# A change to a kernel

A Trainium2 kernel in raw Bass. Each change is traced through the code before it is run; then its result is given, and at the end why.

## The inputs

From the reference program:

~~~python
kernel_name = 'mk_macaron_d1_jaxref_r4_0d79b4'
~~~

The reference program's inputs, by name, type and shape:

~~~text
L0_attn_x: float32 [8, 512, 256]
L0_attn_Wk: float32 [64, 256]
L0_attn_bk: float32 [64]
L0_attn_Wv: float32 [256, 256]
L0_attn_bv: float32 [256]
L0_attn_Wq: float32 [64, 256]
L0_attn_bq: float32 [64]
L0_attn_gamma: float32 [256]
L0_attn_beta: float32 [256]
L0_ffn_wqkv: float32 [2, 256, 1536]
L0_ffn_q_scale: float32 [2, 64]
L0_ffn_k_scale: float32 [2, 64]
L0_ffn_wo: float32 [2, 512, 256]
L0_ffn_ln_g: float32 [2, 256]
L0_ffn_ln_b: float32 [2, 256]
L0_ffn_w1: float32 [2, 256, 1364]
L0_ffn_b1: float32 [2, 1364]
L0_ffn_w2: float32 [2, 682, 256]
L0_ffn_b2: float32 [2, 256]
~~~

## The kernel

This version passes the check below. Parts that the changes do not touch are left out, as marked.

~~~python
import numpy as np
import concourse.bass as bass
from concourse import mybir
from contextlib import ExitStack
F32 = mybir.dt.float32
F32R = mybir.dt.float32r
BF16 = mybir.dt.bfloat16
ALU = mybir.AluOpType
ACT = mybir.ActivationFunctionType
AX = mybir.AxisListType
P = 128
B, N, D = 8, 512, 256
DEPTH, HEADS, DH = 2, 8, 64
INNER = HEADS * DH
WINDOW = 128
HID = int(D * 4 * 2 / 3)
DS = 64
NT = N // P
KT = D // P
PAIRS = HEADS // 2
MT = -(-HID // P)
# ... lines 22 to 24 left out
TTT_LR = 0.01
LN_EPS = 1e-5
LAYERS = 2 * DEPTH
PT_BANK = (4, 5, 3, 4)
# ... lines 29 to 34 stand in the diff
        def sb(name, shape, dt=F32):
            return ctx.enter_context(nc.sbuf_tensor(name, shape, dt))
        credits = {}
        def sem(name, credit=1):
            made = ctx.enter_context(nc.semaphore(name))
            credits[id(made)] = (made, credit)
            return made
        def at(which, count):
            value = count + credits[id(which)][1]
            return max(value, 1) if isinstance(value, int) else value
        HL = 2
        def under(name, words):
            with nc.sbuf_tensor(name, [P, words], F32) as made:
                return made
        Y = sb("Y", [P, B * NT, D])
# ... lines 50 to 56 stand in the diff
        b1 = sb("b1", [P, DEPTH, 2, MT])
# ... lines 58 to 62 left out
        m_hT = under("mid_hT", HL * KT * (N + 1))
        hT = sb("hT", [P, HL, KT * (N + 1)], F32R)
        sq = sb("sq", [P, 2, INNER])
        ssk = sb("ssk", [P, HEADS])
        ssq = sb("ssq", [P, HEADS])
        ssg = sb("ssg", [P, 2, HEADS])
# ... lines 69 to 78 stand in the diff
        nb = sb("nb", [P, HEADS])
# ... lines 80 to 83 left out
        m_oT = under("mid_oT", HL * PAIRS * P)
        oT = sb("oT", [P, HL, PAIRS, P], F32R)
        h2 = sb("h2", [P, NT, D])
        m_h2T = under("mid_h2T", HL * KT * (N + 1))
        h2T = sb("h2T", [P, HL, KT * (N + 1)], F32R)
# ... lines 89 to 91 left out
        rs = sb("rs", [P, 2, 5])
# ... lines 93 to 104 stand in the diff
        s_const = sem("constants_ready", 0)
# ... lines 106 to 118 left out
        w1_loaded, w2_loaded = sem("w1_loaded", 0), sem("w2_loaded", 0)
        qrot, krot = sem("qrot"), sem("krot")
        qt_ps, kt_ps = sem("qt_ps"), sem("kt_ps")
        qt_hi, qt_lo, kt_hi, kt_lo, v_sb = sem("qt_hi"), sem("qt_lo"), sem("kt_hi"), sem("kt_lo"), sem("v_sb")
# ... lines 123 to 137 left out
        h2t_hi, h2t_lo = sem("h2t_hi"), sem("h2t_lo")
# ... lines 139 to 144 stand in the diff
        DP = D // 2
        def columns(buf, part, lo, n):
            return buf[:, part, :].rearrange("p (k c) -> p k c", k=KT)[:, :, lo:lo + n]
        def shifted(buf, part, k, lo, n):
            return buf[:, part, k * N + lo:k * N + lo + n]
        def place(hd):
            return 4 * (hd // 4) + 2 * (hd % 2) + hd // 2 % 2
        def idx(L, b, t):
            return 4 * b + (32 * L + t)
# ... lines 154 to 161 left out
        def flat(ap, lo, n):
            names = "abcde"[:len(ap.shape) - 1]
            return ap.rearrange("p " + " ".join(names) + " -> p (" + " ".join(names) + ")")[:, lo:lo + n]
        def cut(ap, n):
            return ap.rearrange("p (a c) -> p a c", a=n)
        x_in = A["x"].rearrange("b (t p) d -> p b t d", p=P)
        x_out = A["out"].rearrange("b (t p) d -> p b t d", p=P)
        xw_loaded = [sem("xw0_loaded", 0), sem("xw1_loaded", 0)]
        xo_loaded, xo_mixed, xo_stored = sem("x_out_loaded", 0), sem("x_out_mixed"), sem("x_out_stored", 0)
        pair = range(2)
# ... lines 172 to 205 stand in the diff
            return ap.unsqueeze(1).to_broadcast([P, n, ap.shape[-1]])
        def msem(name):
            return sem("mid_" + name, 0)
        def msems(name):
            return [msem(f"{name}{i}") for i in pair]
        T_W = msem("constants")
        t_stored = [msems(f"x_stored{par}_") for par in range(2)]
        t_loaded = [msems(f"x_loaded{par}_") for par in range(2)]
        t_x, t_st, t_mv, t_va, t_rs, t_xz = (msem(k) for k in ("x", "stats", "moments", "var", "rstd", "x_and_z"))
        f_st, f_mv, f_va, f_rs = (msem("out_" + k) for k in ("stats", "moments", "var", "rstd"))
        t_h, t_zt_ps, t_zt = (msems(k) for k in ("h", "zT_ps", "zT"))
# ... lines 217 to 228 stand in the diff
        PIECES = (("wqkv", 1), ("wqkv", 0), ("wqkv", 2), ("wo", 0), ("w1", 0), ("w1", 1), ("w1", 2))
        W1_COLS = ((0, 512), (512, 1024), (1024, W1W))
        def piece_cols(name, j):
            return W1_COLS[j] if name == "w1" else (j * INNER, (j + 1) * INNER)
# ... lines 233 to 246 stand in the diff
            if name == "wo":
                return wo[:, part, :, :]
            lo, hi = piece_cols(name, j)
            return (wqkv if name == "wqkv" else w1)[:, :, part, lo:hi]
        raw_loaded = [sem(f"raw{i}_loaded", 0) for i in range(len(PIECES))]
        wp_hi, wp_lo = sem("piece_hi", 0), sem("piece_lo", 0)
# ... lines 253 to 261 left out
        def width(i):
            name, j, k = NEXT[i]
            lo, hi = piece_cols(name, j)
# ... lines 265 to 281 left out
        def _(e):
# ... lines 283 to 293 left out
            def load_wqkv(L):
# ... lines 295 to 297 left out
                for c, used in ((1, k_ps), (0, q_ps), (2, v_ps)):
                    e.wait_ge(used, at(used, 32 * L))
                    for k in range(KT):
                        e.dma_start(wqkv[:, k, :, c * INNER:(c + 1) * INNER].bitcast(F32), view[:, k, :, c, :]).then_inc(wqkv_loaded[c], 16)
                e.wait_ge(rotq, at(rotq, 32 * L))
                e.dma_start(rot[:, :, :, :].rearrange("p t f d -> p (t f d)"), rot_s[L % 2]).then_inc(rot_loaded, 16)
            def load_rest(L):
                dd = L % 2
                e.wait_ge(nx_stored, at(nx_stored, 16 * len(NEXT)))
                stats_moved(L - 1, B - 1)
                e.wait_ge(wo_ps, at(wo_ps, 32 * L))
# ... lines 309 to 319 stand in the diff
                name, j = PIECES[i]
                src = A[name][0].rearrange("(k p) n -> p k n", p=P)
                if name != "wo":
                    lo, hi = piece_cols(name, j)
                    src = src[:, :, lo:hi]
# ... lines 325 to 329 left out
            def load_next(i):
# ... lines 331 to 334 left out
                else:
                    lo, hi = piece_cols(name, j)
                    e.dma_start(next_part(i, 1), A[name][1, k * P:(k + 1) * P, lo:hi]).then_inc(nx_loaded, 16)
            def store_next(i):
# ... lines 339 to 342 left out
                else:
                    lo, hi = piece_cols(name, j)
# ... lines 345 to 354 left out
            def load_out(b):
                if b == 0:
                    for i in pair:
                        for par in range(2):
# ... lines 359 to 365 stand in the diff
            def load_mid(p, i):
                e.dma_start(x_mid[p % 2][i], x_in[:, 2 * p + i, :, :]).then_inc(t_loaded[p % 2][i], 16)
            def mid_entry(L, b):
                stats_moved(L, b)
                e.wait_ge(kt_ps, at(kt_ps, idx(L, b, NT - 1) + 1))
                e.wait_ge(qt_ps, at(qt_ps, idx(L, b, NT - 1) + 1))
# ... lines 372 to 388 left out
            def sequence(L, b, last=False):
# ... lines 390 to 396 left out
                if last and L + 1 < LAYERS:
                    load_wqkv(L + 1)
                move_stats(L, b, 2, st_moved[1])
# ... lines 400 to 406 stand in the diff
                    load_next(i)
                if L == LAYERS - 1 and last:
                    load_out(b)
                move_stats(L, b, 3, st_moved[1])
                if L % 2 and b == 0:
                    stats_moved(L, b)
                    load_w2(L)
# ... lines 414 to 425 stand in the diff
                    load_rest(L + 1)
                if L == LAYERS - 1 and b:
# ... lines 428 to 433 left out
            load_x(0)
# ... lines 435 to 440 stand in the diff
            mid_stage()
# ... lines 442 to 447 left out
        def _(e):
# ... lines 449 to 473 left out
            def XB(L, b, t):
                n, dd = idx(L, b, t), L % 2
                e.wait_ge(xa_done, at(xa_done, n + 1))
                e.wait_ge(xf_done, at(xf_done, n - 1))
                e.tensor_tensor(xb[:, t % 2, :], xt(Y, b, t), b2[:, dd, :], ALU.add).then_inc(xb_done, 1)
# ... lines 479 to 482 left out
            def LN(L, b, half):
# ... lines 484 to 489 stand in the diff
                    if prev:
                        XB(*prev, t)
# ... lines 492 to 494 left out
                        A1(*ahead, (L, b, 0) if t == 2 else None)
# ... lines 496 to 504 stand in the diff
                    e.wait_ge(late_const, at(late_const, LATE_CONST))
                for L in range(DEPTH * ps, DEPTH * ps + DEPTH):
                    first, last = L == DEPTH * ps, L == DEPTH * ps + DEPTH - 1
                    sequence(L, 0, None if first else (L - 1, B - 1), (L, 1))
                    for b in range(1, B - 1):
# ... lines 510 to 524 left out
            def out_rstd(p, i):
                k = 2 * p + i
                e.wait_ge(f_va, at(f_va, k + 1))
                if p:
                    e.wait_ge(s_ln, at(s_ln, 32 + 4 * (k - 1)))
                e.tensor_tensor(rs0[:, i, :], va0[:, i, :], small[:, 0:1].to_broadcast([P, NT]), ALU.pow).then_inc(f_rs, 1)
                e.wait_ge(f_rs, at(f_rs, 2 * k + 1))
                e.tensor_tensor(off2[:, i, :], rs0[:, i, :], neg2[:, i, :], ALU.mult).then_inc(f_rs, 1)
# ... lines 533 to 562 left out
            for p in range(B // 2):
# ... lines 564 to 569 stand in the diff
            def A0(L, b, t):
# ... lines 571 to 573 left out
                e.activation(columns(hT, 0, t * P, P), cut(bank[2][:, 0:D], KT), ACT.Copy).then_inc(ht_hi, 1)
            def A1(L, b, t):
# ... lines 576 to 581 left out
                e.activation(sq[:, 1, :], bank[1][:, :], ACT.Square).then_inc(sqq, 1)
                e.wait_ge(v_ps, at(v_ps, m + 1))
                e.wait_ge(pv_ps, at(pv_ps, m - 2))
                e.activation(v[:, t, :], bank[2][:, :], ACT.Copy).then_inc(v_sb, 1)
            def A2(L, b, t):
                m = idx(L, b, t)
                e.wait_ge(kt_ps, at(kt_ps, m + 1))
# ... lines 589 to 595 stand in the diff
                e.wait_ge(nb_done, at(nb_done, 4 * n + j + 1))
# ... lines 597 to 643 left out
            def G(L, b, half, i):
                job, mt = 6 * half + i, JOBS[i]
                if L < DEPTH and b == 0 and job == 0:
                    e.wait_ge(b1_step, at(b1_step, (2, 8)[L]))
                    e.wait_ge(wp_lo, at(wp_lo, len(PIECES)))
                e.wait_ge(w1_ps, at(w1_ps, 12 * b + (96 * L + job + 1)))
                e.wait_ge(u_done, at(u_done, 12 * b + (96 * L + job - 1)))
                if mt < MT - 1:
                    e.activation(gg[:, job % 2, :], bank[job % 4][:, 256:512], ACT.Gelu,
                                 bias=b1[:, L % 2, 1, mt:mt + 1]).then_inc(gelu_done, 1)
# ... lines 654 to 659 stand in the diff
                    ahead2 = (L, b, t + 2) if t < NT - 2 else nxt and (*nxt, t - 2)
# ... lines 661 to 676 left out
                e.wait_ge(st_done, at(st_done, idx(L, b, 3) + 1))
# ... lines 678 to 687 stand in the diff
                    if L == DEPTH and b == 1 and mt < NT:
# ... lines 689 to 694 stand in the diff
                    split_hi(1)
# ... lines 696 to 737 left out
            def mid_pair(p):
# ... lines 739 to 741 left out
                for f in range(2):
                    e.wait_ge(t_kq_ps, at(t_kq_ps, 2 * p + f + 1))
                    e.activation(kqT[:, f, :], bank[KQ_BANK[f]][:, :], ACT.Identity, bias=tv[:, 2 * KT + f:2 * KT + f + 1]).then_inc(t_kq, 1)
                e.wait_ge(t_kn_ps, at(t_kn_ps, p + 1))
                for i in pair:
                    m = e.activation(vk[i][:, :, D:D + DS], bank[KQ_BANK[0]][:, :].rearrange("p (c i d) -> p i c d", c=NT, i=2)[:, i, :, :], ACT.Copy)
                m.then_inc(t_kn, 1)
                for i in pair:
# ... lines 750 to 756 stand in the diff
                        e.wait_ge(t_p_ps[i], at(t_p_ps[i], (LV + 1) * p + l + 1))
                        e.activation(mx[i][rows, :, :].rearrange("p c k -> p (c k)"), bank[LP_BANK[i]][rows, 0:256], ACT.Copy).then_inc(t_p[i], 1)
                    if more and l in (3, 4):
                        mid_zT(p + 1, l - 3)
                for i in pair:
                    e.wait_ge(t_i_ps[i], at(t_i_ps[i], TI * p + TI))
                    e.activation(wholeT[i][0:64, :, 64:P], cut(bank[LUT_BANK[i]][0:64, 0:256], NT), ACT.Copy, scale=-1.0).then_inc(t_q[i], 1)
# ... lines 764 to 805 left out
        def _(e):
# ... lines 807 to 834 left out
            def A2(L, b, t, i):
                m = idx(L, b, t)
                src, added, done = ((kr, krot, kt_ps), (qr, qrot, qt_ps))[i]
                e.wait_ge(added, at(added, m + 1))
                for p in range(PAIRS):
                    mm = e.transpose(bank[i][:, p * P:(p + 1) * P], src[:, p * P:(p + 1) * P], ident[:, :])
                mm.then_inc(done, 1)
            def S(L, b, t, half, more):
                n = idx(L, b, t)
                banks = (2 * half, 2 * half + 1)
                slots = slice(0, 2) if t else slice(0, 1)
# ... lines 846 to 848 left out
                for j in banks:
# ... lines 850 to 853 left out
                    if t == 0:
                        e.wait_ge(u_done, at(u_done, 12 * b + (96 * L + j - 3)))
                for s_ in range(2):
                    p = 2 * half + s_
                    for i, (lq, lk) in enumerate(((0, 0), (0, 1), (1, 0))):
# ... lines 859 to 865 stand in the diff
                n = idx(L, b, t)
                bk = PT_BANK[j]
# ... lines 868 to 874 left out
                for g in range(2):
                    for w in range(2 if t else 1):
                        mm = e.transpose(bank[bk][:, (2 * g + w) * P:(2 * g + w + 1) * P],
# ... lines 878 to 920 left out
            def W1(L, b, half, i, more):
# ... lines 922 to 941 left out
                for g in range(2 if mt < MT - 1 else 1):
                    for k in range(KT):
                        mm = split_product(bank[job % 4][:, g * 256:(g + 1) * 256],
# ... lines 945 to 947 left out
            def beta():
                e.wait_ge(late_const, at(late_const, LATE_CONST))
                for i in range(4, len(PIECES)):
                    lo, hi = piece_cols(*PIECES[i])
                    e.wait_ge(raw_loaded[i], at(raw_loaded[i], 32 if i == 6 else 16))
                    for k in range(KT):
                        for c in range(lo // P, hi // P):
                            mm = e.matmul(bank[7][:, 12 * k + c:12 * k + c + 1], raw_w1(PIECES[i][1], k)[:, c * P - lo:c * P - lo + P],
                                          lnb[:, 0, k:k + 1], start=True, stop=True)
                mm.then_inc(beta_ps, 1)
            def next_beta(i, b):
                name, j, k = NEXT[i]
                if name == "w1":
                    lo, hi = piece_cols(name, j)
# ... lines 962 to 964 left out
                    for c in range((hi - lo) // P):
                        mm = e.matmul(bank[7][:, c:c + 1], next_part(i, 1)[:, c * P:c * P + P], lnb[:, 1, k:k + 1], start=True, stop=True)
# ... lines 967 to 998 stand in the diff
                        A1(*ahead)
# ... lines 1000 to 1027 left out
                for mt in range(MT):
                    W1(L, b, 1, mt, bool(nxt))
                    if mt == 1:
                        for i in next_pieces(L, b)[1:2]:
                            next_beta(i, b)
            def transformer(ps):
                if ps:
                    e.wait_ge(t_y, at(t_y, 2 * B))
                    e.wait_ge(s_zero, at(s_zero, 1))
                A0(DEPTH * ps, 0, 0)
                A1(DEPTH * ps, 0, 0)
                A0(DEPTH * ps, 0, 1)
                A2(DEPTH * ps, 0, 0, 0)
                A2(DEPTH * ps, 0, 0, 1)
                for L in range(DEPTH * ps, DEPTH * ps + DEPTH):
                    first, last = L == DEPTH * ps, L == DEPTH * ps + DEPTH - 1
                    sequence(L, 0, None if first else (L - 1, B - 1), (L, 1))
                    for b in range(1, B - 1):
# ... lines 1046 to 1052 stand in the diff
                e.wait_ge(t_h[i], at(t_h[i], p + 1))
                for k in range(KT):
                    if i:
                        e.wait_ge(t_zt[0], at(t_zt[0], 2 * p + k + 1))
                    elif p:
# ... lines 1058 to 1063 left out
            def mid_v(p, i):
                for c in range(NT):
                    bk = V_BANK[i][c // 2]
# ... lines 1067 to 1116 left out
            def mid_levels(p):
                for l in range(LV):
                    for i in pair:
                        if l == 0:
                            e.wait_ge(t_v[0], at(t_v[0], 2 * p + i + 1))
                        else:
                            e.wait_ge(t_m[i], at(t_m[i], (LV - 1) * p + l))
                        e.wait_ge(t_i[i], at(t_i[i], TI * p + (2 * l if l else 1)))
                        blocks(LP_BANK[i], 0, m_up[i][l % 2] if l else m_first[i], inv[i]).then_inc(t_p_ps[i], 1)
                    for i in pair:
                        e.wait_ge(t_p[i], at(t_p[i], (LV + 1) * p + l + 1))
# ... lines 1128 to 1134 stand in the diff
                        blocks(LUT_BANK[i], 0, mx[i], invT[i]).then_inc(t_i_ps[i], 1)
                    if p + 1 < B // 2 and l in (2, 3):
                        mid_zT(p + 1, l - 2)
                for i in pair:
                    e.wait_ge(t_i[i], at(t_i[i], TI * p + 2 * LV))
# ... lines 1140 to 1142 left out
                for i in pair:
                    e.wait_ge(t_p[i], at(t_p[i], (LV + 1) * p + LV + 1))
                    e.wait_ge(t_i[i], at(t_i[i], TI * p + TI))
                    for c in range(NT):
                        m = e.matmul(bank[LUT_BANK[i]][0:64, 64 * c:64 * c + 64], mx[i][64:P, c, :], wholeT[i][64:P, c, 64:P], start=True, stop=True)
                    m.then_inc(t_i_ps[i], 1)
            def mid_memory(p):
                more = p + 1 < B // 2
                def errors(c):
# ... lines 1152 to 1158 stand in the diff
                            e.wait_ge(t_tv, at(t_tv, 8 * p + n - 3))
                        e.matmul(bank[ERR_BANK[n % 4]][:, 0:w], wholeT[i][:, c, :], vk[i][:, c, 0:w], start=True, stop=True).then_inc(t_tv_ps, 1)
# ... lines 1161 to 1227 left out
        def _(e):
            def A0(L, b, t):
                m = idx(L, b, t)
                e.wait_ge(ht_hi, at(ht_hi, m + 1))
                e.tensor_tensor(columns(hT, 1, t * P, P), cut(bank[2][:, 0:D], KT), columns(hT, 0, t * P, P), ALU.subtract).then_inc(ht_lo, 1)
            def A1(L, b, t, LN_of=None):
# ... lines 1234 to 1236 left out
                if m == 0:
# ... lines 1238 to 1243 stand in the diff
                        (sqk, rotk, kr_step, ssk, ssk_done, guard_k), (sqq, rotq, qrot, ssq, ssq_done, guard_q))):
                    f = 2 * (1 - i)
# ... lines 1246 to 1252 stand in the diff
                    e.tensor_tensor(heads(t2[:, i, :]), heads(bank[i][:, :])[:, :, ::-1, :],
# ... lines 1254 to 1260 stand in the diff
            def A2(L, b, t):
                m = idx(L, b, t)
# ... lines 1263 to 1269 stand in the diff
                if j == 0:
# ... lines 1271 to 1317 left out
            def LN_apply(L, b, half, first=0, end=5):
# ... lines 1319 to 1323 left out
                for c, t, k in (((4, 1, 1),) if half else ()) + ((0, 2 * half, 0), (1, 2 * half + 1, 0), (2, 2 * half, 1), (3, 2 * half + 1, 1)):
                    if not first <= c < end:
                        continue
                    cols = slice(k * DP, (k + 1) * DP)
# ... lines 1328 to 1340 stand in the diff
                e.wait_ge(xb_done, at(xb_done, n + 1))
                e.tensor_tensor(xt(Y, b, t), bank[bk][:, 0:D], xb[:, t % 2, :], ALU.add).then_inc(xf_done, 1)
            def mix(b, t):
                e.wait_ge(xf_done, at(xf_done, idx(LAYERS - 1, b, t) + 1))
# ... lines 1345 to 1401 left out
            def sequence(L, b, prev, nxt):
                for t in range(NT):
# ... lines 1404 to 1436 left out
                    if prev:
                        W2(*prev, t)
# ... lines 1439 to 1442 left out
                for mt in range(MT):
# ... lines 1444 to 1455 stand in the diff
                    if L == LAYERS - 1 and b and mt < NT:
# ... lines 1457 to 1622 left out
    half = np.arange(0, DH, 2, dtype=f)
# ... lines 1624 to 1638 left out
    before = np.where(j[:, :WINDOW] < i, f(FAR), f(0))
# ... lines 1640 to 1651 left out
def layouts(I):
# ... lines 1653 to 1658 left out
    full = (MT - 1) * P
# ... lines 1660 to 1662 left out
    out["w1"][..., full + 64:full + 64 + REST] = w1[:, :, 1, full:]
# ... lines 1664 to 1669 stand in the diff
    out["lng"] = g["L0_ffn_ln_g"].reshape(DEPTH, KT, P).transpose(2, 0, 1)
    out["lnb"] = g["L0_ffn_ln_b"].reshape(DEPTH, KT, P).transpose(2, 0, 1)
    b1 = np.zeros((DEPTH, 2, MT * P), np.float32)
    b1[:, :, :HID] = g["L0_ffn_b1"].reshape(DEPTH, 2, HID)
    b1[:, 0, full + 64:full + 64 + REST] = b1[:, 1, full:HID]
# ... lines 1675 to 1692 left out
    A = {n: nc.dram_tensor("in_" + n, a.shape, mybir.dt.from_np(a.dtype), kind="ExternalInput").ap() for n, a in arrays.items()}
# ... lines 1694 to 1697 left out
~~~

## The check

Each version is built for the chip and then run in the instruction-level simulator with its race detector on. The run must end, and the outputs must be finite and agree with the reference within bounds. A version can fail by a data race, a semaphore race, a deadlock, NaN or inf, wrong values, a read of memory that it has not written, or a refusal by the build. The simulator fills memory that was never written with NaN and refuses most reads of bytes that still belong to an earlier tile. The race detector takes semaphore waits and drains, with what follows from them, as order. Queue order serves between TensorE's matmuls and transposes, except in the row-tile case below; on another engine it does not order a compute instruction's write after an earlier compute instruction's read, whatever the distance. It also counts as data races, when nothing orders them, two engines on one PSUM bank and 32-partition quadrant, reads included; two matmuls from different row tiles of one tiling mode into one bank and quadrant; and two Pool instructions in which different Q7 cores both read or both write the same 16 partitions, the cores being counted from each operand's start partition. A wait on an engine's compute instruction covers its earlier compute instructions. Most reads of SBUF or PSUM bytes last written under another tensor's name are refused, padding included.

## Change 1, to the kernel above

~~~diff
--- before.py
+++ after.py
@@ -29,6 +29,7 @@
 REST = HID - (MT - 1) * P
 W1W = HP + (MT - 1) * P
 JOBS = (MT - 1, *range(MT - 1))
+UNITS = 3 * (MT - 1) + 2
 def build(nc, A):
     ctx = ExitStack()
     with ctx:
@@ -50,7 +51,9 @@
         wqkv = sb("wqkv", [P, KT, HL, 3 * INNER], F32R)
         wo = sb("wo", [P, HL, PAIRS, D], F32R)
         w1 = sb("w1", [P, KT, HL, W1W], F32R)
-        w2 = sb("w2", [P, MT, D])
+        w2h = sb("w2h", [P, MT, D], F32R)
+        m_w2l = under("raw_w2", MT * D)
+        w2l = sb("w2l", [P, MT, D], F32R)
         rot = sb("rot", [P, NT, 4, DH])
         lng = sb("lng", [P, DEPTH, KT])
         lnb = sb("lnb", [P, DEPTH, KT])
@@ -69,10 +72,10 @@
         r = sb("r", [P, NT, 2, HEADS])
         t1 = sb("t1", [P, 2, INNER])
         t2 = sb("t2", [P, 2, INNER])
-        kqr = sb("kqr", [P, 2, INNER])
-        kr, qr = kqr[:, 0, :], kqr[:, 1, :]
-        m_qT = under("mid_qT", HL * PAIRS * 2 * P)
-        qT = sb("qT", [P, HL, PAIRS, 2, P], F32R)
+        kr, qr = t1[:, 0, :], t1[:, 1, :]
+        gg, ut = (t2[:, i, :].rearrange("p (a c) -> p a c", a=2) for i in range(2))
+        m_qT = under("mid_qT", HL * PAIRS * P)
+        qT = sb("qT", [P, HL, PAIRS, P], F32R)
         m_kT = under("mid_kT", HL * PAIRS * 2 * P)
         kT = sb("kT", [P, HL, PAIRS, 2, P], F32R)
         v = sb("v", [P, NT, INNER])
@@ -93,12 +96,15 @@
         warm = sb("warm", [P, 2])
         lead = sb("lead", [P, 2])
         pick = sb("pick", [P, P])
-        gg = sb("gg", [P, 2, 2 * P])
-        uT = sb("uT", [P, 2, MT, 2 * P])
+        m_uTh = under("mid_uTh", 2 * MT * 2 * P)
+        uTh = sb("uTh", [P, 2, MT, 2 * P], F32R)
+        m_uTl = under("mid_uTl", 2 * (MT - 1) * 2 * P)
+        uTl = sb("uTl", [P, 2, MT - 1, 2 * P], F32R)
         xb = sb("xb", [P, 2, D])
         rot_s = nc.dram_tensor("rot_scaled", (DEPTH, P, NT * 4 * DH), F32).ap()
         wqkv_s = nc.dram_tensor("wqkv_split", (DEPTH, P, KT * HL * 3 * INNER), F32).ap()
         wo_s = nc.dram_tensor("wo_split", (DEPTH, P, HL * PAIRS * D), F32).ap()
+        w2_s = nc.dram_tensor("w2_split", (DEPTH, HL, P, MT * D), F32).ap()
         w1_s = nc.dram_tensor("w1_split", (DEPTH, P, KT * HL * W1W), F32).ap()
         bank = [ctx.enter_context(nc.psum_tensor(f"bank{i}", [P, 512], F32)) for i in range(8)]
         s_w = sem("weights_loaded", 0)
@@ -139,6 +145,8 @@
         w1_ps = sem("w1_ps", 12)
         gelu_done = sem("gelu_done")
         u_done = sem("u_done", 3)
+        u_hi, u_lo, u_rest = sem("u_hi"), sem("u_lo"), sem("u_rest", 0)
+        w2_hi, w2_lo, w2_stored = sem("w2_hi", 0), sem("w2_lo", 0), sem("w2_stored", 0)
         w2_ps = sem("w2_ps", 4)
         xb_done = sem("xb_done")
         xf_done = sem("xf_done", 4)
@@ -172,34 +180,32 @@
         LV = 5
         TI = 2 * LV + 1
         ROWS = (slice(0, 64), slice(64, P))
-        x_mid = [[cut(ap, NT) for ap in (flat(kqr[:, :, :], 0, 1024), flat(t2[:, :, :], 0, 1024))],
+        x_mid = [[cut(ap, NT) for ap in (flat(t1[:, :, :], 0, 1024), flat(sq[:, :, :], 0, 1024))],
                  [cut(ap, NT) for ap in (flat(pT[:, :, :, :], 1024, 1024), flat(h2[:, :, :], 0, 1024))]]
         hn = [cut(flat(pr[:, :, :], 1024 * i, 1024), NT) for i in pair]
-        z_T = [cut(m_qT[:, 1024 * i:1024 * i + 1024], KT) for i in pair]
-        kqT = cut(flat(t1[:, :, :], 0, 1024), 2)
-        vk = [cut(m[:, 0:NT * (D + DS)], NT) for m in (m_hT, m_h2T)]
-        err = [cut(flat(uT[:, :, :, :], 1280 * i, NT * (D + DS)), NT) for i in pair]
-        step = flat(uT[:, :, :, :], 2560, 512)
+        z_T = [cut(m[:, 0:1024], KT) for m in (m_qT, m_hT)]
+        kqT = cut(m_h2T[:, 0:1024], 2)
+        vk = [cut(m_uTl[:, 1280 * i:1280 * i + NT * (D + DS)], NT) for i in pair]
+        err = [cut(m_uTh[:, 1280 * i:1280 * i + NT * (D + DS)], NT) for i in pair]
+        step = m_uTh[:, 2560:3072]
         a_up = [cut(flat(h[:, :, :], 512 * i, N), NT) for i in pair]
-        state = cut(m_h2T[:, 1280:1280 + 3 * D], 3)
+        state = cut(m_h2T[:, 1024:1024 + 3 * D], 3)
         n_up = [cut(flat(pT[:, :, :, :], 256 * i, NT * 64), NT) for i in pair]
         n_quad = [cut(flat(pT[:, :, :, :], 512 + 256 * i, NT * 64), NT) for i in pair]
         start = [m.rearrange("p (c f k) -> p c f k", c=NT, f=3) for m in (m_oT[:, 0:768], m_hT[:, 1280:2048])]
         inv, invT, m_first = ([m[:, :, f, :] for m in start] for f in range(3))
         wholeT = [cut(m_kT[:, 512 * i:512 * i + N], NT) for i in pair]
         mx = [cut(m_kT[:, 1024 + 256 * i:1280 + 256 * i], NT) for i in pair]
-        m_up = [[cut(flat(sq[:, :, :], 512 * i + 256 * par, 256), NT) for par in range(2)] for i in pair]
+        m_up = [[cut(flat(t2[:, :, :], 512 * i + 256 * par, 256), NT) for par in range(2)] for i in pair]
         mid = flat(v[:, :, :], 0, 1734)
         wv, tw, bv = cut(mid[:, 0:512], KT), cut(mid[:, 512:768], KT), mid[:, 768:1024]
         mask_first, mask_up, mask_level = cut(mid[:, 1024:1216], 3), mid[:, 1216:1280], cut(mid[:, 1280:1536], 4)
         mask_a, eye64, tv = mid[:, 1536:1664], mid[:, 1664:1728], mid[:, 1728:1734]
-        st1 = sb("st1", [P, 2, NT, 6])
-        mv1 = sb("mv1", [P, 2, NT, 2])
-        va1 = sb("va1", [P, 2, 2, NT])
-        neg1 = sb("neg1", [P, 2, NT])
-        rs1 = sb("rs1", [P, 2, 2, NT])
-        off1 = sb("off1", [P, 2, 2, NT])
-        up1 = sb("up1", [P, 2, NT])
+        st1 = m_oT[:, 768:816].rearrange("p (i t k) -> p i t k", i=2, t=NT)
+        mv1, va1, rs1, off1 = (m_oT[:, 816 + 16 * k:832 + 16 * k] for k in range(4))
+        mv1 = mv1.rearrange("p (i t k) -> p i t k", i=2, t=NT)
+        va1, rs1, off1 = (m.rearrange("p (i k t) -> p i k t", i=2, k=2) for m in (va1, rs1, off1))
+        neg1, up1 = (cut(m_oT[:, 880 + 8 * k:888 + 8 * k], 2) for k in range(2))
         neg2 = sb("neg2", [P, 2, NT])
         off2 = sb("off2", [P, 2, NT])
         def over_tiles(ap, n):
@@ -217,12 +223,12 @@
         t_kq_ps, t_kq, t_kn_ps, t_kn = (msem(k) for k in ("kq_ps", "kq", "kn_ps", "kn"))
         t_v_ps, t_v = msems("v_ps"), msems("v")
         t_kk_ps, t_a_ps = msem("kk_ps"), msem("a_ps")
-        t_g, t_qd, t_a, t_m = (msems(k) for k in ("masked", "quadrant", "a_masked", "level_masked"))
-        t_p_ps, t_p, t_i_ps, t_i, t_q = (msems(k) for k in ("mx_ps", "mx", "inverse_ps", "inverse", "inverse_quadrant"))
+        t_g, t_a, t_m = (msems(k) for k in ("masked", "a_masked", "level_masked"))
+        t_p_ps, t_p, t_i_ps, t_i, t_q = (msems(k) for k in ("mx_ps", "mx", "inverse_ps", "inverse", "quadrants"))
         t_tv_ps, t_tv, t_ag_ps, t_ag = (msem(k) for k in ("err_ps", "err", "step_ps", "step"))
         t_s_ps, t_s, t_y_ps, t_y = (msem(k) for k in ("state_ps", "state", "y_ps", "y"))
         s_lower = msem("lower_quadrant_zero")
-        s_zero = msem("hT_zero_again")
+        s_zero = msem("hT_and_rest_zero_again")
         KQ_BANK, V_BANK, KK_BANK, A_BANK = (0, 4), ((6, 3), (0, 1)), (7, 2), (4, 5)
         LP_BANK, LU_BANK, LUT_BANK = (6, 3), (7, 2), (4, 5)
         ERR_BANK, STEP_BANK, STATE_BANK, Y_BANK = (7, 2, 6, 3), 4, (5, 0, 4), ((7, 2), (5, 1))
@@ -233,14 +239,14 @@
         def raw_piece(i):
             name, j = PIECES[i]
             if name == "wqkv":
-                return cut(flat(uT[:, :, :, :], i * 1024, 1024), KT)
+                return cut(m_uTh[:, i * 1024:i * 1024 + 1024], KT)
             if name == "wo":
-                return cut(flat(w2[:, :, :], 0, PAIRS * D), PAIRS)
+                return cut(m_uTl[:, 0:PAIRS * D], PAIRS)
             return cut(flat((h, h2)[j][:, :, :], 0, 1024), KT)
         def raw_w1(j, k):
             lo, hi = W1_COLS[j]
             if j == 2:
-                return flat((w2[:, 4:6, :], gg[:, :, :])[k], 0, hi - lo)
+                return m_uTl[:, 1024 + k * (hi - lo):1024 + (k + 1) * (hi - lo)]
             return raw_piece(4 + j)[:, k, :]
         def split_piece(i, part):
             name, j = PIECES[i]
@@ -309,11 +315,19 @@
                 e.dma_start(wo[:, :, :, :].rearrange("p s a n -> p (s a n)").bitcast(F32), wo_s[dd]).then_inc(wo_loaded, 16)
                 e.wait_ge(w1_ps, at(w1_ps, 96 * L))
                 e.dma_start(w1[:, :, :, :].rearrange("p k s n -> p (k s n)").bitcast(F32), w1_s[dd]).then_inc(w1_loaded, 16)
-                if L % DEPTH and dd == 0:
-                    load_w2(L)
             def load_w2(L):
                 e.wait_ge(w2_ps, at(w2_ps, 32 * L))
-                e.dma_start(w2[:, :, :], A["w2"][L % 2].rearrange("(k p) n -> p k n", p=P)).then_inc(w2_loaded, 16)
+                if L:
+                    e.wait_ge(w2_stored, at(w2_stored, 32 * min(L, DEPTH)))
+                if L < DEPTH:
+                    e.dma_start(cut(m_w2l, MT), A["w2"][L].rearrange("(k p) n -> p k n", p=P)).then_inc(w2_loaded, 16)
+                else:
+                    for part, to in enumerate((w2h, w2l)):
+                        e.dma_start(to[:, :, :].rearrange("p k n -> p (k n)").bitcast(F32), w2_s[L % 2, part]).then_inc(w2_loaded, 16)
+            def store_w2(L):
+                e.wait_ge(w2_lo, at(w2_lo, 3 * (L + 1)))
+                for part, made in enumerate((w2h, w2l)):
+                    e.dma_start(w2_s[L, part], made[:, :, :].rearrange("p k n -> p (k n)").bitcast(F32)).then_inc(w2_stored, 16)
             def load_x(b):
                 e.dma_start(Y[:, NT * b:NT * b + NT, :], x_in[:, b, :, :]).then_inc(xw_loaded[b % 2], 16)
             def load_raw(i):
@@ -359,7 +373,7 @@
                             e.wait_ge(t_stored[par][i], at(t_stored[par][i], 16 * 2))
                 if b == B - 1:
                     e.wait_ge(xo_loaded, at(xo_loaded, 16 * b))
-                    e.wait_ge(qrot, at(qrot, idx(LAYERS - 1, b, NT - 1) + 1))
+                    e.wait_ge(qt_ps, at(qt_ps, idx(LAYERS - 1, b, NT - 1) + 1))
                 elif b:
                     e.wait_ge(xo_stored, at(xo_stored, 16 * b))
                 e.dma_start(out_buffer(b), x_out[:, b, :, :]).then_inc(xo_loaded, 16)
@@ -400,7 +414,6 @@
                 if L == 0 and b == 0:
                     e.wait_ge(wp_lo, at(wp_lo, len(PIECES)))
                     e.wait_ge(b1_step, at(b1_step, 2))
-                    e.dma_start(w2[:, :, :], A["w2"][0].rearrange("(k p) n -> p k n", p=P)).then_inc(w2_loaded, 16)
                 for i in next_pieces(L, b)[0:1]:
                     if b:
                         e.wait_ge(nx_stored, at(nx_stored, 16 * i))
@@ -414,12 +427,14 @@
                 for i in next_pieces(L, b)[1:2]:
                     stats_moved(L, b)
                     e.wait_ge(nx_loaded, at(nx_loaded, 16 * i))
-                    e.wait_ge(qrot, at(qrot, idx(L, b + 1, 0) + 1))
+                    e.wait_ge(qt_ps, at(qt_ps, idx(L, b + 1, 0) + 1))
                     load_next(i)
                 for i in next_pieces(L, b):
                     store_next(i)
                 if L == 0:
                     store_layer0(b)
+                if L < DEPTH and b == 4:
+                    store_w2(L)
                 if L == DEPTH - 1 and last:
                     mid_entry(L, b)
                 if last and L + 1 < LAYERS:
@@ -435,6 +450,7 @@
             for i in range(len(PIECES)):
                 load_raw(i)
             load_x(1)
+            load_w2(0)
             e.wait_ge(rot_scaled, at(rot_scaled, 2))
             e.dma_start(rot_s[1], rot_other.rearrange("p t d -> p (t d)")).then_inc(split_stored, 16)
             transformer(0)
@@ -484,6 +500,10 @@
                 w = 4 + half
                 e.wait_ge(s_pln, at(s_pln, 2 * b + (16 * L + half + 1)))
                 e.tensor_tensor(rs[:, half, 0:w], vare[:, half, 0:w], small[:, 0:1].to_broadcast([P, w]), ALU.pow).then_inc(rs_done, 1)
+            def U_lo(L, b, half, i):
+                job, f = 6 * half + i, 8 * L + b
+                e.wait_ge(u_hi, at(u_hi, 12 * f + job + 1))
+                e.tensor_tensor(uTl[:, half, JOBS[i], :], ut[:, job % 2, :], uTh[:, half, JOBS[i], :], ALU.subtract).then_inc(u_lo, 1)
             def sequence(L, b, prev, nxt):
                 for t in range(NT):
                     ahead = (L, b, t + 1) if t < NT - 1 else nxt and (*nxt, 0)
@@ -496,9 +516,11 @@
                     if L == 0 and t == 0 and b < B - 1:
                         entry_rstd(b + 1)
                 LN(L, b, 1)
-                if L == DEPTH and b == 0:
-                    for i in pair:
-                        out_rstd(B // 2 - 1, i)
+                for half in range(2):
+                    for i in range(1, MT):
+                        U_lo(L, b, half, i)
+                        if L == DEPTH and b == 0 and half and i in (3, 5):
+                            out_rstd(B // 2 - 1, i // 3 - (i == 3))
             def transformer(ps):
                 A1(DEPTH * ps, 0, 0)
                 if ps == 0:
@@ -564,6 +586,8 @@
                 mid_pair(p)
             e.wait_ge(t_s_ps, at(t_s_ps, 3 * B // 2))
             e.memset(hT[:, :, N:N + 1].bitcast(F32), 0.0).then_inc(s_zero, 1)
+            e.wait_ge(t_y, at(t_y, 2 * B))
+            e.memset(uTh[:, :, MT - 1, :].bitcast(F32), 0.0).then_inc(s_zero, 1)
             transformer(1)
         @block.scalar
         def _(e):
@@ -589,7 +613,7 @@
                 e.wait_ge(s_ps, at(s_ps, 4 * m))
                 e.activation(kT[:, 0, :, t % 2, :], cut(bank[0][:, :], PAIRS), ACT.Copy).then_inc(kt_hi, 1)
                 e.wait_ge(qt_ps, at(qt_ps, m + 1))
-                e.activation(qT[:, 0, :, t % 2, :], cut(bank[1][:, :], PAIRS), ACT.Copy).then_inc(qt_hi, 1)
+                e.activation(qT[:, 0, :, :], cut(bank[1][:, :], PAIRS), ACT.Copy).then_inc(qt_hi, 1)
             def S(L, b, t, j):
                 n = idx(L, b, t)
                 wide = 2 * WINDOW if t else WINDOW
@@ -654,6 +678,19 @@
                 else:
                     e.activation(gg[0:REST, job % 2, :], bank[job % 4][64:64 + REST, 0:256], ACT.Gelu,
                                  bias=b1[64:64 + REST, L % 2, 0, mt:mt + 1]).then_inc(gelu_done, 1)
+            def U_hi(L, b, job):
+                half, i = divmod(job, MT)
+                mt, f = JOBS[i], 8 * L + b
+                e.wait_ge(u_done, at(u_done, 12 * f + job + 1))
+                if i == 0:
+                    e.wait_ge(w2_ps, at(w2_ps, idx(L, b, 0) + 2 * half - 2))
+                if L == DEPTH and b == 0 and job == 0:
+                    e.wait_ge(s_zero, at(s_zero, 2))
+                rows = P if mt < MT - 1 else REST
+                e.activation(uTh[0:rows, half, mt, :], ut[0:rows, job % 2, :], ACT.Copy).then_inc(u_hi, 1)
+            def split_w2_hi(L, k):
+                e.wait_ge(w2_loaded, at(w2_loaded, 16 * (L + 1)))
+                e.activation(w2h[:, 2 * k:2 * k + 2, :], cut(m_w2l, MT)[:, 2 * k:2 * k + 2, :], ACT.Copy).then_inc(w2_hi, 1)
             def sequence(L, b, prev, nxt):
                 for t in range(NT):
                     ahead = (L, b, t + 1) if t < NT - 1 else nxt and (*nxt, 0)
@@ -678,10 +715,15 @@
                 move_first_halves(e, 3, st_moved[1])
                 for mt in range(MT):
                     G(L, b, 0, mt)
+                    if mt:
+                        U_hi(L, b, mt - 1)
                     if mt == 4:
                         H2T(L, b, 1)
                 for mt in range(MT):
                     G(L, b, 1, mt)
+                    U_hi(L, b, MT + mt - 1)
+                    if L < DEPTH and b == 0 and 1 <= mt <= 3:
+                        split_w2_hi(L, mt - 1)
                     if mt == 0:
                         for i in next_pieces(L, b)[1:2]:
                             next_hi(i)
@@ -689,6 +731,7 @@
                         for i in pair:
                             out_norm(B // 2 - 1, mt // 2, 2 * (mt % 2) + i)
                 table(ACT.Exp)
+                U_hi(L, b, 2 * MT - 1)
             def transformer(ps):
                 if ps == 0:
                     split_hi(0)
@@ -750,7 +793,7 @@
                     if more:
                         mid_h(p + 1, i)
                     e.wait_ge(t_g[i], at(t_g[i], 2 * p + 2))
-                    e.activation(n_quad[i][0:64, :, :], cut(bank[KK_BANK[i]][0:64, :], NT)[:, :, 64:P], ACT.Copy, scale=TTT_LR).then_inc(t_qd[i], 1)
+                    e.activation(n_quad[i][0:64, :, :], cut(bank[KK_BANK[i]][0:64, :], NT)[:, :, 64:P], ACT.Copy, scale=TTT_LR).then_inc(t_q[i], 1)
                 for l in range(LV + 1):
                     for i in pair:
                         rows = ROWS[1] if l == LV else slice(0, P)
@@ -859,7 +902,7 @@
                         for g in range(2):
                             rows = slice(64 * g, 64 * g + 64)
                             out = bank[2 * half + g][:, :].rearrange("p (h w k) -> p h w k", h=2, w=2)[:, s_, slots, :]
-                            m = e.matmul(out, qT[rows, lq, p, t % 2, :], kT[rows, lk, p, slots, :], start=(i == 0), stop=(i == 2), skip_group_check=True)
+                            m = e.matmul(out, qT[rows, lq, p, :], kT[rows, lk, p, slots, :], start=(i == 0), stop=(i == 2), skip_group_check=True)
                             if s_ == 1 and i == 2:
                                 m.then_inc(s_ps, 1)
             def PT(L, b, t, j):
@@ -967,32 +1010,42 @@
                     mm.then_inc(beta_ps, 1)
             def W2(L, b, t, lo, hi, bk=7):
                 n = idx(L, b, t)
+                f, half = 8 * L + b, t // 2
                 if L == 0 and t == 0 and lo == 0:
                     e.wait_ge(b1_step, at(b1_step, 2 + (0, 0, 0, 0, 2, 4, 6, 6)[b]))
                 if lo == 0:
-                    if t == 0:
-                        e.wait_ge(w2_loaded, at(w2_loaded, 16 * L + 16))
-                    e.wait_ge(u_done, at(u_done, 12 * b + (96 * L + 6 * (t // 2) + 6)))
+                    if t == 0 and L < DEPTH:
+                        e.wait_ge(w2_lo, at(w2_lo, 3 * (L + 1)))
+                    elif t == 0:
+                        e.wait_ge(w2_loaded, at(w2_loaded, 32 * L))
+                    e.wait_ge(u_hi, at(u_hi, 12 * f + 6 * half + 6))
+                    e.wait_ge(u_lo, at(u_lo, 10 * f + 5 * half + 5))
+                    e.wait_ge(u_rest, at(u_rest, 2 * f + half + 1))
                     if bk == 7:
                         e.wait_ge(xf_done, at(xf_done, n))
-                for mt in range(lo, hi):
-                    rows = P if mt < MT - 1 else REST
-                    mm = e.matmul(bank[bk][:, 0:D], uT[0:rows, t // 2, mt, (t % 2) * P:(t % 2 + 1) * P],
-                                  w2[0:rows, mt, :], start=(mt == 0), stop=(mt == MT - 1))
-                if hi == MT:
+                cols = slice((t % 2) * P, (t % 2 + 1) * P)
+                for unit in range(lo, hi):
+                    mt, i = divmod(unit, 3)
+                    if mt < MT - 1:
+                        left, right = (uTh, uTh, uTl)[i][:, half, mt, cols], (w2h, w2l, w2h)[i][:, mt, :]
+                    else:
+                        rows = (64 + REST, REST)[i]
+                        left, right = uTh[0:rows, half, mt, cols], (w2h, w2l)[i][0:rows, mt, :]
+                    mm = e.matmul(bank[bk][:, 0:D], left, right, start=(unit == 0), stop=(unit == UNITS - 1))
+                if hi == UNITS:
                     mm.then_inc(w2_ps, 1)
             def sequence(L, b, prev, nxt):
                 for t in range(NT):
                     ahead = (L, b, t + 1) if t < NT - 1 else nxt and (*nxt, 0)
                     ahead2 = (L, b, t + 2) if t < NT - 2 else nxt and (*nxt, t - 2)
-                    cuts = ((0, 3, 4, 5, MT), (0, 4, 4, 5, MT), (0, 4, 4, 5, MT), (0, 3, 3, 4, MT))[t]
+                    cuts = ((0, 9, 12, 14, UNITS), (0, 11, 11, 14, UNITS), (0, 11, 11, 14, UNITS), (0, 8, 8, 11, UNITS))[t]
                     def fill(k):
-                        lo = cuts[k] + (t == 0 and k == 0)
+                        lo = cuts[k] + 3 * (t == 0 and k == 0)
                         if prev and lo < cuts[k + 1]:
                             W2(*prev, t, lo, cuts[k + 1])
                     S(L, b, t, 0, bool(nxt))
                     if t == 0 and prev:
-                        W2(*prev, t, 0, 1)
+                        W2(*prev, t, 0, 3)
                     S(L, b, t, 1, bool(nxt))
                     fill(0)
                     if ahead:
@@ -1046,7 +1099,7 @@
                         sequence(L, b, (L, b - 1), (L, b + 1))
                     sequence(L, B - 1, (L, B - 2), None if last else (L + 1, 0))
                 for t in range(NT):
-                    W2(L, B - 1, t, 0, MT, 7 - t)
+                    W2(L, B - 1, t, 0, UNITS, 7 - t)
                     if ps == 0 and 0 < t < NT - 1:
                         mid_zT(0, t - 1)
             def mid_zT(p, i):
@@ -1128,7 +1181,7 @@
                         e.wait_ge(t_i[i], at(t_i[i], TI * p + 2 * l + 1))
                         if l == 0:
                             e.wait_ge(t_g[i], at(t_g[i], 2 * p + 2))
-                            e.wait_ge(t_qd[i], at(t_qd[i], p + 1))
+                            e.wait_ge(t_q[i], at(t_q[i], 2 * p + 1))
                         blocks(LU_BANK[i], 0, invT[i], mx[i]).then_inc(t_i_ps[i], 1)
                         if l == 0:
                             e.wait_ge(t_a[i], at(t_a[i], p + 1))
@@ -1152,7 +1205,7 @@
                     for i in pair:
                         n, w = 2 * c + i, D + DS if c else D
                         if c == 0:
-                            e.wait_ge(t_q[i], at(t_q[i], p + 1))
+                            e.wait_ge(t_q[i], at(t_q[i], 2 * p + 2))
                         if c % 2 == 0:
                             e.wait_ge(t_v[i], at(t_v[i], 2 * p + c // 2 + 1))
                         if n > 3:
@@ -1238,6 +1291,9 @@
                     e.wait_ge(rot_scaled, at(rot_scaled, 2))
                 if L == 0 and b and t == 1:
                     e.wait_ge(nx_stored, at(nx_stored, 16 * 2 * b))
+                if t == 1:
+                    e.wait_ge(u_hi, at(u_hi, 12 * (8 * L + b)))
+                    e.wait_ge(u_lo, at(u_lo, 10 * (8 * L + b)))
                 def heads(ap):
                     return ap.rearrange("p (h c j) -> p h c j", h=HEADS, c=2)
                 for i, (squared, rotated, added, sums, summed, read) in enumerate((
@@ -1246,7 +1302,7 @@
                     e.wait_ge(squared, at(squared, m + 1))
                     e.wait_ge(read, at(read, m))
                     e.tensor_reduce(sums[:, :], sq[:, i, :].rearrange("p (h d) -> p h d", h=HEADS), AX.X, ALU.add).then_inc(summed, 1)
-                    e.wait_ge(added, at(added, m))
+                    e.wait_ge((kt_ps, qt_ps)[i], at((kt_ps, qt_ps)[i], m))
                     e.tensor_tensor(t1[:, i, :].rearrange("p (h d) -> p h d", h=HEADS),
                                     bank[i][:, :].rearrange("p (h d) -> p h d", h=HEADS),
                                     rot[:, t, f:f + 1, :].to_broadcast([P, HEADS, DH]), ALU.mult)
@@ -1254,7 +1310,6 @@
                                     rot[:, t, f + 1:f + 2, :].to_broadcast([P, HEADS, DH]).rearrange("p h (c j) -> p h c j", c=2),
                                     ALU.mult).then_inc(rotated, 1)
                     e.wait_ge(rotated, at(rotated, m + 1))
-                    e.wait_ge((kt_ps, qt_ps)[i], at((kt_ps, qt_ps)[i], m))
                     e.tensor_tensor((kr, qr)[i], t1[:, i, :], t2[:, i, :], ALU.add).then_inc(added, 1)
                     if LN_of and i == 0:
                         LN_moments(*LN_of)
@@ -1263,7 +1318,7 @@
                 e.wait_ge(kt_hi, at(kt_hi, m + 1))
                 e.tensor_tensor(kT[:, 1, :, t % 2, :], cut(bank[0][:, :], PAIRS), kT[:, 0, :, t % 2, :], ALU.subtract).then_inc(kt_lo, 1)
                 e.wait_ge(qt_hi, at(qt_hi, m + 1))
-                e.tensor_tensor(qT[:, 1, :, t % 2, :], cut(bank[1][:, :], PAIRS), qT[:, 0, :, t % 2, :], ALU.subtract).then_inc(qt_lo, 1)
+                e.tensor_tensor(qT[:, 1, :, :], cut(bank[1][:, :], PAIRS), qT[:, 0, :, :], ALU.subtract).then_inc(qt_lo, 1)
             def S(L, b, t, j):
                 n = idx(L, b, t)
                 wide = 2 * WINDOW if t else WINDOW
@@ -1328,13 +1383,25 @@
                     e.tensor_scalar(h2[:, t, cols], xt(Y, b, t)[:, cols], mv[:, half, c, 0:1], rs[:, half, c:c + 1],
                                     ALU.subtract, ALU.mult).then_inc(h2n_done, 1)
             def U(L, b, half, i):
-                job, mt = 6 * half + i, JOBS[i]
+                job, mt, f = 6 * half + i, JOBS[i], 8 * L + b
                 e.wait_ge(gelu_done, at(gelu_done, 12 * b + (96 * L + job + 1)))
-                if i == 0:
-                    e.wait_ge(w2_ps, at(w2_ps, idx(L, b, 0) + 2 * half - 2))
+                e.wait_ge(u_hi, at(u_hi, 12 * f + job - 1))
+                if i < 2:
+                    e.wait_ge(u_lo, at(u_lo, 10 * f + 5 * half - 1 + i))
+                elif i == 2:
+                    e.wait_ge(u_rest, at(u_rest, 2 * f + half + 1))
+                else:
+                    e.wait_ge(u_lo, at(u_lo, 10 * f + 5 * half + i - 2))
                 rows = P if mt < MT - 1 else REST
-                e.scalar_tensor_tensor(uT[0:rows, half, mt, :], bank[job % 4][0:rows, 0:256], b1[0:rows, L % 2, 0, mt:mt + 1],
+                e.scalar_tensor_tensor(ut[0:rows, job % 2, :], bank[job % 4][0:rows, 0:256], b1[0:rows, L % 2, 0, mt:mt + 1],
                                        gg[0:rows, job % 2, :], ALU.add, ALU.mult).then_inc(u_done, 1)
+            def U_rest(L, b, half):
+                e.wait_ge(u_hi, at(u_hi, 12 * (8 * L + b) + 6 * half + 1))
+                e.tensor_tensor(uTh[64:64 + REST, half, MT - 1, :], ut[0:REST, 0, :], uTh[0:REST, half, MT - 1, :], ALU.subtract).then_inc(u_rest, 1)
+            def split_w2_lo(L, k):
+                e.wait_ge(w2_hi, at(w2_hi, 3 * L + k + 1))
+                cols = slice(2 * k, 2 * k + 2)
+                e.tensor_tensor(w2l[:, cols, :], cut(m_w2l, MT)[:, cols, :], w2h[:, cols, :], ALU.subtract).then_inc(w2_lo, 1)
             def W2(L, b, t, bk=7):
                 n = idx(L, b, t)
                 e.wait_ge(w2_ps, at(w2_ps, n + 1))
@@ -1444,12 +1511,17 @@
                     U(L, b, 0, mt)
                     if mt == 1:
                         LN_moments(L, b, 1)
+                        U_rest(L, b, 0)
                     if mt == 2:
                         LN_apply(L, b, 1)
                     if mt == 4:
                         H2T(L, b, 1)
                 for mt in range(MT):
                     U(L, b, 1, mt)
+                    if mt == 1:
+                        U_rest(L, b, 1)
+                    if L < DEPTH and b == 0 and mt > 2:
+                        split_w2_lo(L, mt - 3)
                     for i in next_pieces(L, b)[mt:mt + 1]:
                         next_beta(i)
                         next_lo(i)
@@ -1664,6 +1736,7 @@
     out["w1"][..., HP:] = w1[:, :, 1, :full]
     out["w2"] = np.zeros((DEPTH, HP, D), np.float32)
     out["w2"][:, :HID] = g["L0_ffn_w2"]
+    out["w2"][:, full + 64:full + 64 + REST] = g["L0_ffn_w2"][:, full:]
     sw = np.r_[DH // 2:DH, 0:DH // 2]
     qs, ks = g["L0_ffn_q_scale"], g["L0_ffn_k_scale"]
     out["qks"] = np.broadcast_to(np.stack([qs, qs[:, sw], ks, ks[:, sw]], 1).reshape(1, -1), (P, DEPTH * 4 * DH))
~~~

### Trace

1. The hunks in order.
   - `UNITS = 3 * (MT - 1) + 2` is new.
   - `w2` becomes `w2h` and `w2l`, the latter over `m_w2l`.
   - `kr`, `qr` move into `t1`. `gg` and the new `ut` move into `t2`. `qT` loses its slot axis.
   - `uT` becomes `uTh` over `m_uTh` and `uTl` over `m_uTl`. `w2_s` is added in DRAM.
   - Semaphores `u_hi`, `u_lo`, `u_rest`, `w2_hi`, `w2_lo`, `w2_stored` are added. `t_qd` folds into `t_q`.
   - The mid-stage views and the raw weight pieces are re-homed, the pieces into `m_uTh` and `m_uTl`.
   - The DMA queue gets `store_w2`, an early `load_w2(0)` and a load of two parts for L >= 2.
   - The engine before the scalar block gets `U_lo` and a memset of `uTh[:, :, MT - 1, :]` before `transformer(1)`. Scalar gets `U_hi` and `split_w2_hi`. Vector gets `U_rest`, `split_w2_lo` and new waits in `U` and `A1`. The matmul `W2` runs 17 units per tile.
   - The host layout of `w2` repeats its last rows at 64.

2. Sizes. HID = int(256*4*2/3) = 682, MT = 6, REST = 682 - 640 = 42, UNITS = 17. `uTh` is 2*6*256 = 3072 words per partition, `uTl` is 2*5*256 = 2560. Half 0, mt 5 of `uTh` is words 1280..1535; half 1, mt 5 is 2816..3071.

3. `ut` has two slots. Is a slot overwritten before its readers finish? `U` of job n waits `at(u_hi, 12 * f + job - 1)`, which covers job n-2. For `u_lo`, i = 0 needs the former half's i = 4, count 10f+5half-1; i = 1 needs i = 5, count 10f+5half; i >= 3 needs i-2. For i = 2 the other reader is `U_rest`, and `u_rest` at 2f+half+1 is awaited. These counts fit: five `U_lo`, six `U_hi` and one `U_rest` per half.

4. Could these waits form a cycle? `U` 2 on Vector needs `U_rest`, issued after `U` 1, which needs `U_hi` 0. Scalar issues `U_hi(mt-1)` after `G(mt)`, so `U_hi` 0 follows `G` 1, and `G` 1 waits `u_done` only for earlier jobs. `U` 3 needs `U_lo` 1, which is queued after `LN(L, b, 1)`; the moments for that are issued after `U` 1. The next `G(3)` needs only job 1. No cycle shows in the printed lines.

5. `gg` and `ut` share `t2` with `A1`. `A1` at t = 1 waits `at(u_hi, 12 * (8 * L + b))` and `at(u_lo, 10 * (8 * L + b))`, all jobs of the earlier sequences. The `A1` of t = 0 of the next sequence is issued before this sequence's `G` calls, because `ahead` at t = 3 is `(*nxt, 0)`. `kr` in `t1` is guarded by the moved wait on `(kt_ps, qt_ps)[i]` before the multiply. The order of the first `gg` write after that last `A1` passes through partly unprinted lines.

6. `w2` split counts. Three `split_w2_hi` per layer (mt 1..3) and three `split_w2_lo` (mt 3..5) match `3 * (L + 1)`. `w2_loaded` gets 16 for L = 0, 16 for L = 1, then 32 each: at L = 2 it is 64 = 32*2, at L = 3 it is 96 = 32*3. The lines that issue the L = 2 load are not printed. `load_w2(1)` waits for `w2_ps` at 32 and `w2_stored` at 32, so the bytes are free. `w2l` lies over `m_w2l`, but each column pair is read as raw and written as `w2l` before `W2` reads it, and all 128 rows are covered.

7. The raw pieces in `m_uTh` are read before `uTh` is written: `G` at L = 0, b = 0, job 0 waits `wp_lo` for all pieces and `b1_step` at 2, and every `U_hi` follows that. In `m_uTl`, wo takes words 0..1023 and the last w1 piece 1024..1791, within 2560.

8. The last block of `W2`. Units 15 and 16 have mt = 5 and `rows = (64 + REST, REST)[i]`, so unit 15 takes `left = uTh[0:106, half, 5, cols]` against `w2h[0:106, 5, :]`. Which partitions of `uTh` mt 5 have been written under that name? `U_hi` writes `uTh[0:rows, half, mt, :]` with rows = REST, partitions 0..41. `U_rest` writes `uTh[64:64 + REST, ...]`, partitions 64..105. `U_lo` writes only `uTl`. Partitions 42..63 get nothing from these.

9. Does a memset close the gap? The only one is `e.memset(uTh[:, :, MT - 1, :].bitcast(F32), 0.0)`, placed after `t_y` reaches 2 * B, before `transformer(1)`. `U_hi` waits `at(s_zero, 2)` only at `L == DEPTH`. So it serves layers 2 and 3. For `transformer(0)` no memset appears. An unprinted line is unchanged and cannot name `uTh`, a name this diff creates; the older kernel had `uT`.

10. What do partitions 42..63 hold in pass 0? `raw_piece(1)` was loaded into `m_uTh[:, 1024:2048]`, covering words 1280..1535, and `raw_piece(2)` into 2048..3071, covering 2816..3071. Those bytes were last written under "mid_uTh". Numerically they meet rows 42..63 of `w2` block 5, which are zero, so the products would be zero with finite raw weights. But the read is of bytes last written under another tensor's name, which the check refuses whatever value they multiply.

11. Time of the first such read: sequence (0, 1), t = 0, `W2(0, 0, 0, ...)`. Unit 15 lies in the last cut, 14 to 17. Every schedule reaches it, as nothing before it stops.

12. The remaining places, briefly. `t_q` counts 2p+1 for the quadrant copy and 2p+2 for the inverse quadrant, in Scalar's order. The single-slot `qT` is rewritten after a wait on `s_ps` at 4m, which covers the previous tile's score matmuls. `load_out` and `load_next` now wait `qt_ps` because `qr` lies in `t1`. No earlier failure is found.

13. Weighing: the certain fault is the 106-row stationary read in the first pass with partitions 42..63 unwritten under `uTh`. It comes in layer 0, before the mid stage and any later doubt. The forecast is a refused read of bytes that still belong to the raw weight tile.

Verdict before the run: it reads memory that it has not written, or goes out of bounds (chance of passing: 7 in 100).

### Result

The version read memory that it had not written, or went out of bounds.

~~~text
RuntimeError: Attempt to read data for sbuf tensor uTh (id: 54) accessed memory that's potentially conflicting with
  - mid_uTh (line 48, 
~~~

## Trying a fix

Steps 8 to 10 found this fault. The message, cut after `mid_uTh (line 48,`, names a read of `uTh` (id 54) over bytes of `mid_uTh`: the 106-row unit of `W2` meets partitions 42 to 63, unwritten in pass 0. They need zeros after `wp_lo`, before the first `U_hi`.

~~~diff
--- before.py
+++ after.py
@@ -516,4 +516,7 @@
                     if L == 0 and t == 0 and b < B - 1:
                         entry_rstd(b + 1)
+                if L == 0 and b == 0:
+                    e.wait_ge(wp_lo, at(wp_lo, len(PIECES)))
+                    e.memset(uTh[:, :, MT - 1, :].bitcast(F32), 0.0).then_inc(s_zero, 1)
                 LN(L, b, 1)
                 for half in range(2):
@@ -685,6 +688,6 @@
                 if i == 0:
                     e.wait_ge(w2_ps, at(w2_ps, idx(L, b, 0) + 2 * half - 2))
-                if L == DEPTH and b == 0 and job == 0:
-                    e.wait_ge(s_zero, at(s_zero, 2))
+                if L % DEPTH == 0 and b == 0 and job == 0:
+                    e.wait_ge(s_zero, at(s_zero, 3 if L else 1))
                 rows = P if mt < MT - 1 else REST
                 e.activation(uTh[0:rows, half, mt, :], ut[0:rows, job % 2, :], ACT.Copy).then_inc(u_hi, 1)
@@ -1087,5 +1090,5 @@
                 if ps:
                     e.wait_ge(t_y, at(t_y, 2 * B))
-                    e.wait_ge(s_zero, at(s_zero, 1))
+                    e.wait_ge(s_zero, at(s_zero, 3))
                 A0(DEPTH * ps, 0, 0)
                 A1(DEPTH * ps, 0, 0)
~~~

The memset gives partitions 42 to 63 of both last blocks finite zeros under `uTh` before `U_hi` and `U_rest` write their rows. `LN(0, 0, 1)` already needs moments issued after `U` 1, which follows `wp_lo`, so the new wait should close no cycle. `s_zero` now ends at 3, and both printed later waits are adjusted. The risks are a left-out wait on `s_zero` and a race among the re-homed buffers that the refusal hid. Chance of passing: 76 in 100.

The patched version passed the check.

The pass bears out the cause; the patched version was not run on a chip. The patch removes the refused read and undoes no part of the change. It only quiets the check: by the code the products of partitions 42 to 63 are zero with or without it. It orders slightly more than needed: the memset waits for seven pieces though `m_uTh` holds three, and the matmul queue's wait for 3 covers a memset of `uTh` where 2 covers `hT`. That `LN(0, 0, 1)` "already needs moments" rests on left-out lines. No run tested the wait hunks alone.

## Why change 1 failed

The deciding rule is the check's: most reads of SBUF or PSUM bytes last written under another tensor's name are refused, this matmul's among them, whatever value they hold. Before the change `W2` read the last block as `uT[0:rows, ...]` with rows = REST, so it took only written partitions.

By the code only the checker objects: rows 682..703 of the padded `w2` are zero, so finite raw weights in partitions 42..63 contribute zero (not run on a chip).

The trace in hindsight. The forecast was right, and steps 8 to 10 decided it. Recounted: 17 units, 3072 and 2560 words, `w2_loaded` at 64 and 96, five `U_lo`, six `U_hi` and one `U_rest` per half, all agree. Step 9's claim that the memset "serves layers 2 and 3" holds. Step 5 leaves the order of the first `gg` write to unprinted lines, and step 6 does so for the L = 2 load. The patched version leaves the lines of both unchanged and passed the simulator, which settles them there, not on a chip.

To carry over. When a matmul's row range is widened over a gap to pack two row groups, list who writes every partition of the gap under that tensor's name in every pass, including the first, and not only the pass that follows the memset.
